# A change to a kernel

A Trainium2 kernel in raw Bass. Each change is traced through the code before it is run; then its result is given, and at the end why.

## The inputs

From the reference program:

~~~python
kernel_name = 'mk_seq_preln_d4_jaxref_r8_6b16f7'
~~~

The reference program's inputs, by name, type and shape:

~~~text
L0_attn_x: float32 [8, 512, 128]
L0_attn_Wq: float32 [128, 128]
L0_attn_Wk: float32 [128, 64]
L0_attn_Wv: float32 [128, 64]
L0_attn_memory: float32 [64, 64]
L0_attn_memory_norm: float32 [64]
L0_attn_memory_weight: float32 [1]
L0_ffn_gate_v: float32 [8, 128]
L0_ffn_gate_g: float32 [8]
L0_ffn_gate_b: float32 [8]
L0_ffn_w1_v: float32 [8, 512, 128]
L0_ffn_w1_g: float32 [8, 512]
L0_ffn_b1: float32 [8, 512]
L0_ffn_w2_v: float32 [8, 128, 512]
L0_ffn_w2_g: float32 [8, 128]
L0_ffn_b2: float32 [8, 128]
L1_attn_qK: float32 [128, 128]
L1_attn_qV: float32 [128, 128]
L1_attn_kK: float32 [128, 128]
L1_attn_kV: float32 [128, 128]
L1_attn_vK: float32 [128, 128]
L1_attn_vV: float32 [128, 128]
L1_attn_pK: float32 [128, 128]
L1_attn_pV: float32 [128, 128]
L1_attn_fK: float32 [512, 128]
L1_attn_fV: float32 [512, 128]
L1_ffn_Wg: float32 [128, 6]
L1_ffn_bg: float32 [6]
L1_ffn_W1: float32 [6, 128, 256]
L1_ffn_b1: float32 [6, 256]
L1_ffn_W2: float32 [6, 256, 128]
L1_ffn_b2: float32 [6, 128]
L2_attn_fw_in_w: float32 [512, 128]
L2_attn_fw_conv_w: float32 [256, 1, 4]
L2_attn_fw_conv_b: float32 [256]
L2_attn_fw_xproj_w: float32 [40, 256]
L2_attn_fw_dt_w: float32 [256, 8]
L2_attn_fw_dt_b: float32 [256]
L2_attn_fw_Alog: float32 [256, 16]
L2_attn_fw_Dp: float32 [256]
L2_attn_fw_out_w: float32 [128, 256]
L2_attn_bw_in_w: float32 [512, 128]
L2_attn_bw_conv_w: float32 [256, 1, 4]
L2_attn_bw_conv_b: float32 [256]
L2_attn_bw_xproj_w: float32 [40, 256]
L2_attn_bw_dt_w: float32 [256, 8]
L2_attn_bw_dt_b: float32 [256]
L2_attn_bw_Alog: float32 [256, 16]
L2_attn_bw_Dp: float32 [256]
L2_attn_bw_out_w: float32 [128, 256]
L2_attn_proj_w: float32 [128, 256]
L2_attn_proj_b: float32 [128]
L2_attn_ln_w: float32 [128]
L2_attn_ln_b: float32 [128]
L2_ffn_gate_W: float32 [128, 8]
L2_ffn_W1: float32 [8, 128, 64]
L2_ffn_b1: float32 [8, 64]
L2_ffn_W2: float32 [8, 64, 128]
L2_ffn_b2: float32 [8, 128]
L2_ffn_Ws1: float32 [128, 64]
L2_ffn_bs1: float32 [64]
L2_ffn_Ws2: float32 [64, 128]
L2_ffn_bs2: float32 [128]
L2_ffn_route_scale: float32 []
L3_attn_Wq: float32 [128, 128]
L3_attn_Wk: float32 [128, 128]
L3_attn_Wv: float32 [128, 128]
L3_ffn_gate_w: float32 [16, 128]
L3_ffn_expert_bias: float32 [16]
L3_ffn_w_gate: float32 [16, 128, 128]
L3_ffn_w_up: float32 [16, 128, 128]
L3_ffn_w_down: float32 [16, 128, 128]
L3_ffn_shared_gate_w: float32 [128, 128]
L3_ffn_shared_up_w: float32 [128, 128]
L3_ffn_shared_down_w: float32 [128, 128]
~~~

## The kernel

This version passes the check below. Parts that the changes do not touch are left out, as marked.

~~~python
from contextlib import ExitStack
import concourse.bass as bass
from concourse import mybir
F32 = mybir.dt.float32
BF16 = mybir.dt.bfloat16
ALU = mybir.AluOpType
ACT = mybir.ActivationFunctionType
AX = mybir.AxisListType
P = 128
NB = 8
L = 512
T = NB * L
NT = T // P
TC = L // P
D = 128
# ... lines 16 to 33 left out
    S.pending, S.clears, S.n_cleared = [], [], len(clears)
# ... lines 35 to 73 left out
def layer_norm(nc, S, src, dst, aside=None, affine=None):
# ... lines 75 to 77 left out
    S.pending, S.clears, S.primes = [], [], []
# ... lines 79 to 82 left out
    with ExitStack() as ctx:
        def sb(name, shape, dt=F32):
            return ctx.enter_context(nc.sbuf_tensor(f"ln_{name}{call}", shape, dt))
# ... lines 86 to 196 left out
def layer_norm_twice(nc, S, src, once, twice):
# ... lines 198 to 200 left out
    S.pending, S.primes = [], []
    clears, S.clears = S.clears, []
# ... lines 203 to 206 left out
    with ExitStack() as ctx:
        def sb(name, shape, dt=F32):
            return ctx.enter_context(nc.sbuf_tensor(f"ln2_{name}{call}", shape, dt))
# ... lines 210 to 306 left out
def mixture(nc, S, f):
    E, EG, K, kind = f.E, f.EG, f.K, f.kind
    U, R, LAG = len(f.units), 4, 2
# ... lines 310 to 325 left out
    S.pending, S.clears, S.primes = [], [], []
# ... lines 327 to 330 left out
    with ExitStack() as ctx:
        def sb(name, shape, dt=F32):
            return ctx.enter_context(nc.sbuf_tensor(f"{f.name}_{name}", shape, dt))
        def ps(name, shape):
            return ctx.enter_context(nc.psum_tensor(f"{f.name}_{name}", shape, F32))
# ... lines 336 to 350 left out
        spread = ps("spread", [P, 2, L])
# ... lines 352 to 477 left out
        def _(act):
# ... lines 479 to 485 left out
            def copy_gates(c):
                act.wait_ge(f.turned_done, c + 1)
                nc.scalar.activation(gates_b[:, chunk(c)], turned[:, :, :].rearrange("p t n -> p (t n)"),
                                     ACT.Copy).then_inc(f.turned_copied, 1)
# ... lines 490 to 523 left out
        def _(dve):
# ... lines 525 to 603 left out
            def add(c):
# ... lines 605 to 608 left out
                nc.vector.tensor_tensor(S.x[:, chunk(c)], S.x[:, chunk(c)], y[:, :], ALU.add).then_inc(f.added, 1)
# ... lines 610 to 699 left out
    S.at = s
# ... lines 701 to 732 left out
def attend(nc, S, a):
# ... lines 734 to 736 left out
    with ExitStack() as ctx:
        def sb(name, shape, dt=F32):
            return ctx.enter_context(nc.sbuf_tensor(f"{a.name}_{name}", shape, dt))
        def ps(name, shape):
            return ctx.enter_context(nc.psum_tensor(f"{a.name}_{name}", shape, F32))
# ... lines 742 to 759 left out
        if a.causal:
            SPAN = [[(0, 0, L), (L, P, L - P)], [(0, 2 * P, 2 * P), (2 * P, 3 * P, P)]]
        else:
            SPAN = [[(0, 0, L), (L, 0, L)]] * 2
# ... lines 764 to 783 left out
        def _(sp):
# ... lines 785 to 800 left out
            def body(b, A, B, k):
                first = isinstance(b, int) and b == 0
# ... lines 803 to 882 left out
        def _(pe):
# ... lines 884 to 905 left out
            def scores_of_keys(bb, w, j, k):
# ... lines 907 to 912 left out
                for kt in range(2):
                    col, first, wide = SPAN[kp][kt]
# ... lines 915 to 921 left out
            def products(bb, w, k, kt):
# ... lines 923 to 929 left out
                col, first, wide = SPAN[kp][kt]
# ... lines 931 to 969 left out
        def _(act):
# ... lines 971 to 977 left out
            def evacuate(bb, g):
# ... lines 979 to 981 left out
                nc.scalar.activation(pv_sb[g % 2][:, :], pv[:, :], ACT.Copy).then_inc(s.evacuated, 1)
# ... lines 983 to 1040 left out
    S.pj = s
    S.setup_primes += [(s.copied, 3), (s.q_parts, 2), (s.k_parts, 2), (s.stored[0], STORES), (s.stored[1], STORES)]
def layer0_attention(nc, S, inp, f):
# ... lines 1044 to 1047 left out
    with ExitStack() as ctx:
        def sb(name, shape, dt=F32):
            return ctx.enter_context(nc.sbuf_tensor(f"p0_{name}", shape, dt))
# ... lines 1051 to 1066 left out
def layer0_project(nc, S, a, w, f):
# ... lines 1068 to 1071 left out
    sigma, summed, inverted, widened, spread_inv, retrieved, num_copied, merged = (
        sem(f"m0_{n}") for n in ("sigma", "den", "inverted", "widened", "spread", "num", "num_copied", "merged"))
    step, k_step = sem("m0_step"), sem("m0_k_step")
    squared, counted, rooted, gained, listed, copied_out = (
        sem(f"m0_wn_{n}") for n in ("squared", "summed", "rooted", "gained", "diagonal", "spread"))
# ... lines 1077 to 1082 left out
    with ExitStack() as ctx:
        def sb(name, shape, dt=F32):
            return ctx.enter_context(nc.sbuf_tensor(f"p0_{name}", shape, dt))
        def ps(name, shape):
            return ctx.enter_context(nc.psum_tensor(f"p0_{name}", shape, F32))
# ... lines 1088 to 1099 left out
        num, spread, den = ps("num", [P, L]), ps("spread", [P, L]), ps("den", [P, TC, 2])
# ... lines 1101 to 1178 left out
        def _(act):
            act.wait_ge(w.loaded, w.count)
            nc.scalar.activation(S.w_mem[:, :], S.w_mem[:, :], ACT.Sigmoid).then_inc(opened, 1)
            def copy_num(c):
# ... lines 1183 to 1185 left out
                nc.scalar.activation(num_f[:, :], num[:, :], ACT.Copy).then_inc(num_copied, 1)
            def widen(c):
# ... lines 1188 to 1190 left out
                nc.scalar.activation(inv_w[:, :, :, :], inv_t[:, :, :].rearrange("p t (g o) -> p t g o", o=1)
                                     .to_broadcast([P, TC, 2, KV]), ACT.Copy).then_inc(widened, 1)
            for c in range(NB):
# ... lines 1194 to 1196 left out
                nc.scalar.activation(qf[k][:, :], q_ps, ACT.Copy).then_inc(s.copied, 1)
# ... lines 1198 to 1204 left out
                nc.scalar.activation(qp[k][:, 0, :], qf[k][:, :], ACT.Copy).then_inc(rounded, 1)
# ... lines 1206 to 1208 left out
                nc.scalar.activation(kf[k][:, :], k_ps[0:KV, :], ACT.Copy).then_inc(s.copied, 1)
                act.wait_ge(s.copied, 3 * c + 5)
                nc.scalar.activation(kp[k][:, 0, :], kf[k][:, :], ACT.Copy).then_inc(k_rounded, 1)
                act.wait_ge(s.projected, 3 * c + 3)
                nc.scalar.activation(vf[k][:, :, :], v_ps[:, :, 0:KV], ACT.Copy).then_inc(s.copied, 1)
# ... lines 1214 to 1239 left out
        def _(dve):
# ... lines 1241 to 1248 left out
            def elu(c):
# ... lines 1250 to 1258 left out
                nc.vector.scalar_tensor_tensor(out=sg[:, :], in0=sg[:, :], scalar=-2.0, in1=high[k][:, :],
                                               op0=ALU.mult, op1=ALU.add).then_inc(sigma, 1)
# ... lines 1261 to 1265 left out
            def merge(c):
# ... lines 1267 to 1269 left out
                nc.vector.scalar_tensor_tensor(out=S.x[:, chunk(c)], in0=inv[:, :], scalar=S.w_mem[:, 0:1],
                                               in1=S.x[:, chunk(c)], op0=ALU.mult, op1=ALU.add).then_inc(merged, 1)
# ... lines 1272 to 1300 left out
def combine(nc, S, a, dst, weight=None):
# ... lines 1302 to 1304 left out
    spread, multiplied = sem(f"{nm}_spread"), sem(f"{nm}_multiplied")
    with ExitStack() as ctx:
        num = ctx.enter_context(nc.sbuf_tensor(f"{nm}_num", [P, 4, L], F32))
        den = ctx.enter_context(nc.sbuf_tensor(f"{nm}_den", [P, L], F32))
# ... lines 1309 to 1327 left out
        def _(pe):
            pe.wait_ge(picked, 2)
            pe.wait_ge(inverse, 1)
            for b in range(NB):
                if b >= 4:
                    pe.wait_ge(multiplied, b - 3)
                nc.tensor.matmul(inv[:, b % 4, :], pick[:, b, :], den[:, :], start=True, stop=True).then_inc(spread, 1)
        @block.vector
        def _(dve):
            dve.wait_ge(den_loaded, 16)
            nc.vector.reciprocal(den[:, :], den[:, :]).then_inc(inverse, 1)
            for b in range(NB):
                dve.wait_ge(num_loaded[b % 4], 16 * (b // 4 + 1))
                dve.wait_ge(spread, b + 1)
# ... lines 1342 to 1344 left out
                else:
# ... lines 1346 to 1348 left out
                    nc.vector.scalar_tensor_tensor(out=to, in0=num[:, b % 4, :], scalar=weight, in1=to,
                                                   op0=ALU.mult, op1=ALU.add).then_inc(multiplied, 1)
# ... lines 1351 to 1363 left out
    S.pt = s
    S.setup_primes += [(s.expd, 2), (s.turned, 4), (s.taken, 2), (s.summed, 2), (s.merged, 1)]
def pattention(nc, S, name, src, keys, values, groups, a=None, merge=None):
# ... lines 1367 to 1371 left out
    first = [sum(groups[:g]) for g in range(ng)]
    scale = float(D) ** -0.5
# ... lines 1374 to 1377 left out
    with ExitStack() as ctx:
        def sb(n, shape, dt=F32):
            return ctx.enter_context(nc.sbuf_tensor(f"{name}_{n}", shape, dt))
        def ps(n, shape):
            return ctx.enter_context(nc.psum_tensor(f"{name}_{n}", shape, F32))
# ... lines 1383 to 1491 left out
        def _(act):
            def take(c, n):
# ... lines 1494 to 1501 left out
                nc.scalar.activation((qf, kf, vf)[n][k][:, :], outs[n][:, :], ACT.Copy).then_inc(pj.copied, 1)
            for u in range(NT + 2):
                if u < NT:
                    act.wait_ge(s.negated, t0 + u + 1)
                    act.wait_ge(s.turned, t0 + u + 1)
                    for g in range(ng):
                        last = nc.scalar.activation(
                            prob[:, u % 4, first[g]:first[g] + groups[g], :],
                            sc[:, u % 2, first[g] * P:(first[g] + groups[g]) * P].rearrange("p (n m) -> p n m", m=P),
# ... lines 1511 to 1513 left out
                if u >= 2:
# ... lines 1515 to 1520 left out
                    nc.scalar.activation(turned[k][:, :, (v % 4) * P:(v % 4 + 1) * P],
                                         tp[:, v % 2, 0:nt * P].rearrange("p (n m) -> p n m", m=P),
                                         ACT.Copy).then_inc(s.taken, 1)
# ... lines 1524 to 1529 left out
        def _(dve):
# ... lines 1531 to 1537 left out
            def norm(u):
# ... lines 1539 to 1541 left out
                for g in range(ng):
                    p = prob[:, u % 4, first[g]:first[g] + groups[g], :]
# ... lines 1544 to 1580 left out
def layer1_attention(nc, S, inp):
    a = new_attention(nc, S, "a1", 16, True)
    s = S.pt
    with ExitStack() as ctx:
        def sb(n, shape, dt=F32):
            return ctx.enter_context(nc.sbuf_tensor(f"a1_{n}", shape, dt))
        g = sb("g", [D, T])
        keys, fkeys, pkeys = sb("keys", [D, 3 * P]), sb("fkeys", [D, 4 * P]), sb("pkeys", [D, P])
        values, fvalues, pvalues = sb("values", [P, 3, D]), sb("fvalues", [P, 4, D]), sb("pvalues", [P, D])
# ... lines 1590 to 1594 left out
        S.pending = [(dst, src, s.loaded) for dst, src in loads] + S.pending
# ... lines 1596 to 1599 left out
        def kept(n, shape, dt=F32):
            return held.enter_context(nc.sbuf_tensor(f"a1q_{n}", shape, dt))
# ... lines 1602 to 1607 left out
        def merge_inner(dve, c, y):
            nc.vector.tensor_tensor(g[:, chunk(c)], S.h[:, chunk(c)], y, ALU.add).then_inc(s.merged, 1)
# ... lines 1610 to 1612 left out
        def merge_outer(dve, c, y):
            nc.vector.tensor_tensor(g[:, chunk(c)], g[:, chunk(c)], y, ALU.add).then_inc(s.merged, 1)
            dve.wait_ge(s.merged, s.merged_base + c + 2)
            nc.vector.tensor_tensor(S.x[:, chunk(c)], S.x[:, chunk(c)], g[:, chunk(c)], ALU.add)
        s.merged_base = NB
        pattention(nc, S, "a1f", S.h, fkeys[:, :], [fvalues[:, n, :] for n in range(4)], [4], merge=merge_outer)
LOG1P = ((1.0091787943684127, 1.1116931889027009), (-0.08503787137606685, 3.273833261641785),
         (-1.43055840539456, 2.7158022586526567), (-2.329466773006516, 0.4346164918572432))
LOG1P_SCALE = 0.0051261021233726485
def layer2_mamba(nc, S, inp):
    sem = S.sem
    INNER, STATES, RANK, TAPS = 2 * D, 16, D // 16, 4
    H2 = INNER // P
    UNITS = 2 * NB
    LAG = 3
    BY_POOL = (2, 4, 6, 11, 13, 15)
    COPY_AT = {3: 2, 5: 4, 11: 11, 14: 13, 15: 15}
# ... lines 1630 to 1636 stand in the diff
        width = 0
        for name, n in (("in", 2 * INNER), ("xproj", H2 * (96 + RANK)), ("out", H2 * D), ("dt_b", H2),
                        ("conv_b", H2), ("Dp", H2), ("Alog", H2 * STATES)):
            cols[name] = (width, width + n)
            width += n
# ... lines 1642 to 1648 left out
        neg_a = [sb(f"neg_a{d}", [P, H2 * STATES]) for d in range(2)]
        shifts = sb("shifts", [P, len(LOG1P)])
# ... lines 1651 to 1655 left out
        S.pending += [(proj[:, :, :].rearrange("p k c -> p (k c)"), inp["a2_projT"], loaded),
                      (small[:, :], inp["a2_smallT"], loaded)]
        bank = ctx.enter_context(nc.psum_tensor("a2_bank", [P, 2, L], F32))
        conv_done = sem("a2_conv_done")
        def pe_conv(b, d, k, taps_now=tuple(reversed(range(TAPS)))):
            for j in taps_now:
                shift = TAPS - 1 - j
                n = L - shift
                dst, src = (bank[:, k, shift:L], S.h[:, bass.ds(b * L, n)]) if d == 0 else (bank[:, k, 0:n], S.h[:, bass.ds(b * L + shift, n)])
# ... lines 1665 to 1667 left out
                last.then_inc(conv_done, 1)
        class Prepare:
            def vector(self, dve, c):
                if c == 0:
                    for q, (shift, _) in enumerate(LOG1P):
# ... lines 1673 to 1678 stand in the diff
                        for k in range(H2):
                            nc.vector.tensor_scalar(diag[d][:, k, :], S.ident[:, :], w(d, "Dp")[:, k:k + 1], None,
                                                    ALU.mult)
                if c == NB:
                    dve.wait_ge(prepared, 2)
# ... lines 1684 to 1693 left out
            def gpsimd(self, pool):
                pool.wait_ge(loaded, 8 * 16)
                for d in range(2):
                    nc.gpsimd.tensor_tensor(
                        taps[d][:, :, :], taps[d][:, :, :],
                        w(d, "in")[:, 0:INNER].rearrange("p (o c) -> p o c", o=1).to_broadcast([P, TAPS, INNER]),
                        ALU.mult).then_inc(scaled, 1)
        layer_norm(nc, S, S.x, S.h, Prepare())
        with ExitStack() as inner:
            def si(n, shape, dt=F32):
                return inner.enter_context(nc.sbuf_tensor(f"a2_{n}", shape, dt))
            capped_a = [si(f"capped_a{d}", [P, H2, STATES]) for d in range(2)]
# ... lines 1706 to 1710 left out
            spread = si("spread", [P, 4, 4, L])
# ... lines 1712 to 1716 left out
            du = inner.enter_context(nc.psum_tensor("a2_du", [P, H2, L], F32))
            drive = inner.enter_context(nc.psum_tensor("a2_drive", [P, H2, L], F32))
            bc_rows = nc.dram_tensor("a2_bc_rows", (2, 2 * STATES, L), F32).ap()
# ... lines 1720 to 1729 left out
            drive_done, scanned, g_done, g_used = (sem(f"a2_{n}") for n in ("drive_done", "scanned", "g_done", "g_used"))
            last_product = sem("a2_last_product")
            gated_done, o_summed, o_done, p_summed, p_done = (
                sem(f"a2_{n}") for n in ("gated_done", "o_summed", "o_done", "p_summed", "p_done"))
            MOST = 3.0e38
            def wait(eng, s, value):
                if not isinstance(value, int) or value > 0:
                    eng.wait_ge(s, value)
            def h_of(b, off=0, n=L):
                return S.h[:, bass.ds(b * L + off, n)]
            def out_of(b):
                return h_of(b)
            def pe_gate_sum(U, d, n):
                if STATES * U + n + 1 == STATES * UNITS:
                    nc.tensor.wait_ge(last_product, 1)
                else:
                    nc.tensor.wait_ge(g_done, STATES * U + n + 1)
                if n == 0:
                    wait(nc.tensor, gated_done, U)
                    for k in range(H2):
                        nc.tensor.matmul(y[:, k, :], diag[d][:, k, :], u[:, d, k, :], start=True, stop=False)
                for k in range(H2):
                    last = nc.tensor.matmul(y[:, k, :], S.ident[:, :], g[:, n % 8, k, :], start=False,
                                            stop=(n == STATES - 1))
                last.then_inc(g_used, 1)
            def pe_out(U, d):
                nc.tensor.wait_ge(gated_done, U + 1)
                for k in range(H2):
                    lo = cols["out"][0] + k * D
                    last = nc.tensor.matmul(bank[:, 0, :], pack[d][:, lo:lo + D], gated[:, k, :],
                                            start=(k == 0), stop=(k == H2 - 1))
# ... lines 1761 to 1768 stand in the diff
                    nc.tensor.wait_ge(u_done, 2 * V + n + 1)
                    nc.tensor.matmul(bank[:, k, :], pack[d][:, INNER + k * P:INNER + (k + 1) * P], h_of(b),
                                     start=True, stop=True).then_inc(z_done, 1)
            def pe_xproj(d, V):
                nc.tensor.wait_ge(sz_done, 2 * V + 1)
                for k in range(H2):
                    lo = cols["xproj"][0] + k * (96 + RANK)
                    last = nc.tensor.matmul(bank[0:96 + RANK, 1, :], pack[d][:, lo:lo + 96 + RANK], u[:, d, k, :],
                                            start=(k == 0), stop=(k == H2 - 1))
                last.then_inc(xproj_done, 1)
            def pe_dpre(d, V):
                nc.tensor.wait_ge(sz_done, 2 * V + 2)
                nc.tensor.wait_ge(xp_copied, V + 1)
                for k in range(H2):
                    nc.tensor.matmul(bank[:, k, :], dt_w[d][96:, k * P:(k + 1) * P], xp[96:, :],
                                     start=True, stop=True).then_inc(dpre_done, 1)
            def pe_unit(b, d, first, last_unit, ahead=True, projects=True):
                U = 2 * b + d
                nb, nd = (b, 1) if d == 0 else (b + 1, 0)
                for n in range(STATES):
# ... lines 1789 to 1792 left out
                    elif not first:
                        pe_gate_sum(U - 1, 1 - d, STATES - LAG + n)
                    if not last_unit:
                        if n == 2:
                            nc.tensor.wait_ge(soft_read, 2 * U + 1)
                            wait(nc.tensor, o_done, U - 1)
                            wait(nc.tensor, p_done, b - 1 if d == 0 else b)
                        if n in (2, 3):
                            pe_conv(nb, nd, 0, (3, 2) if n == 2 else (1, 0))
                        if n == 5:
                            pe_z(nb, nd, U + 1)
                        if n == 6:
                            pe_xproj(nd, U + 1)
                        if n == 7:
                            pe_dpre(nd, U + 1)
                    if n == 13 and not first:
                        if not last_unit:
                            nc.tensor.wait_ge(delta_done, U + 2)
                        pe_out(U - 1, 1 - d)
                    if n in (14, 15) and ahead:
                        if n == 14:
                            nc.tensor.wait_ge(delta_done, U + 2)
                        pe_conv(b + 1, d, 1, (3, 2) if n == 14 else (1, 0))
            def act_silu(d, V, between=lambda: None):
                wait(nc.scalar, g_used, STATES * (V - 1))
                for n, k in enumerate((1, 0)):
                    nc.scalar.wait_ge(conv_done, 2 * V + n + 1)
                    nc.scalar.activation(u[:, d, k, :], bank[:, k, :], ACT.Silu, bias=w(d, "conv_b")[:, k:k + 1]
                                         ).then_inc(u_done, 1)
                between()
                for n, k in enumerate((1, 0)):
                    nc.scalar.wait_ge(z_done, 2 * V + n + 1)
                    nc.scalar.activation(sz[:, d, k, :], bank[:, k, :], ACT.Silu).then_inc(sz_done, 1)
            def act_copy_xproj(V):
                nc.scalar.wait_ge(xproj_done, V + 1)
                wait(nc.scalar, rows_stored, 16 * V)
                wait(nc.scalar, dpre_done, 2 * V)
                nc.scalar.activation(xp[:, :], bank[0:96 + RANK, 1, :], ACT.Copy).then_inc(xp_copied, 1)
            def act_soft(d, V):
                wait(nc.scalar, delta_done, V)
                for k in range(H2):
                    nc.scalar.wait_ge(dpre_done, 2 * V + k + 1)
                    nc.scalar.activation(soft_t[:, k, :], bank[:, k, :], ACT.Abs, bias=w(d, "dt_b")[:, k:k + 1])
                    wait(nc.scalar, capped, V)
                    nc.scalar.activation(soft_r[:, k, :], bank[:, k, :], ACT.Relu, bias=w(d, "dt_b")[:, k:k + 1],
# ... lines 1838 to 1841 left out
            def act_square(V, q):
                wait(nc.scalar, multiplied, len(LOG1P) * (V - 1) + q)
                nc.scalar.activation(bank[:, :, :], soft_t[:, :, :], ACT.Square, bias=shifts[:, q:q + 1]
                                     ).then_inc(squared, 1)
            def act_first_squares():
                for q in range(len(LOG1P)):
                    for k in range(H2):
                        wait(nc.scalar, half_multiplied, H2 * (q - 1) + k + 1)
                        nc.scalar.activation(bank[:, k, :], soft_t[:, k, :], ACT.Square, bias=shifts[:, q:q + 1]
                                             ).then_inc(half_squared, 1)
            def act_decay(U, d, n):
                wait(nc.scalar, scanned, H2 * (STATES * U + n - 3))
# ... lines 1854 to 1857 left out
            def act_du(V):
                nc.scalar.wait_ge(du_pooled, V + 1)
                wait(nc.scalar, drive_done, H2 * (STATES * V - 1))
                nc.scalar.activation(du[:, :, :], du_s[:, :, :], ACT.Copy).then_inc(du_done, 1)
            def act_drive(U, d, m):
                i, s = BY_POOL.index(m), STATES * U + m
                nc.scalar.wait_ge(pd_done, len(BY_POOL) * U + i + 1)
                for k in range(H2):
# ... lines 1866 to 1871 stand in the diff
                nc.scalar.wait_ge(capped, U + 1)
                nc.scalar.wait_ge(delta_done, U + 1)
                for n in range(STATES):
                    if n == 0:
                        act_decay(U, d, 0)
                    if n < STATES - 1:
                        act_decay(U, d, n + 1)
                    if n in COPY_AT:
                        act_drive(U, d, COPY_AT[n])
                    if n == 6 and last_unit:
                        act_drive(U, d, 6)
                    if n == 2 and d == 1 and projects:
                        nc.scalar.wait_ge(p_summed, b)
# ... lines 1885 to 1890 stand in the diff
                    if n == 7:
                        act_copy_xproj(U + 1)
                    if n == 8:
                        act_soft(nd, U + 1)
                    if 9 <= n < 9 + len(LOG1P):
# ... lines 1896 to 1901 stand in the diff
                    nc.vector.wait_ge(soft_done, V + 1)
                else:
                    nc.vector.wait_ge(multiplied, len(LOG1P) * (V - 1) + q)
                nc.vector.scalar_tensor_tensor(bank[:, :, :] if q == len(LOG1P) - 1 else delta[:, d, :, :],
                                               bank[:, :, :], LOG1P[q][1],
                                               soft_t[:, :, :] if q == 0 else delta[:, d, :, :], ALU.add, ALU.mult
                                               ).then_inc(multiplied, 1)
            def dve_cap(d, V):
                nc.vector.wait_ge(soft_read, 2 * V + 2)
                chain = Chain(nc.vector, cap_step, 3 * V)
                chain(nc.vector.tensor_scalar(ceiling[:, :, :], ceiling[:, :, :], 1.0, MOST, ALU.add, ALU.min))
                chain(nc.vector.reciprocal(ceiling[:, :, :], ceiling[:, :, :]))
                chain(nc.vector.tensor_scalar(ceiling[:, :, :], ceiling[:, :, :], -2.0 ** 125, None, ALU.mult))
                for k in range(H2):
                    last = nc.vector.tensor_scalar(capped_a[d][:, k, :], neg_a[d][:, k * STATES:(k + 1) * STATES],
                                                   ceiling[:, k, :], None, ALU.max)
                last.then_inc(capped, 1)
            def dve_first_factors():
                for q in range(len(LOG1P)):
                    for k in range(H2):
# ... lines 1922 to 1926 left out
                        nc.vector.scalar_tensor_tensor(bank[:, k, :] if q == len(LOG1P) - 1 else delta[:, 0, k, :],
                                                       bank[:, k, :], LOG1P[q][1],
                                                       soft_t[:, k, :] if q == 0 else delta[:, 0, k, :],
                                                       ALU.add, ALU.mult).then_inc(half_multiplied, 1)
            def dve_delta(d, V):
                if V == 0:
                    nc.vector.wait_ge(half_multiplied, H2 * len(LOG1P))
                else:
                    nc.vector.wait_ge(multiplied, len(LOG1P) * V)
                nc.vector.scalar_tensor_tensor(delta[:, d, :, :], bank[:, :, :], LOG1P_SCALE, soft_r[:, :, :],
                                               ALU.mult, ALU.add).then_inc(delta_done, 1)
            def dve_drive(U, n):
                s, pair = STATES * U + n, n // 2
                if n == 0:
                    nc.vector.wait_ge(du_done, U + 1)
                if n % 2 == 0:
# ... lines 1943 to 1952 stand in the diff
                wait(nc.vector, g_used, s - 7)
                way = slice(None) if d == 0 else slice(None, None, -1)
                for k in range(H2):
                    nc.vector.wait_ge(drive_done, H2 * s + k + 1)
                    to = drive[:, k, way] if s == STATES * UNITS - 1 else g[:, n % 8, k, way]
                    nc.vector.tensor_tensor_scan(to, decay[:, n % 4, k, way],
                                                 drive[:, k, way], 0.0, ALU.mult, ALU.add).then_inc(scanned, 1)
            def dve_last_product():
                n = STATES - 1
                nc.vector.wait_ge(scanned, H2 * STATES * UNITS)
                nc.vector.tensor_tensor(g[:, n % 8, :, :], drive[:, :, :],
                                        spread[:, n // 2 % 4, 2 + n % 2:3 + n % 2, :].to_broadcast([P, H2, L]),
                                        ALU.mult).then_inc(last_product, 1)
            def dve_gated(U, d):
# ... lines 1967 to 1976 stand in the diff
                for n in range(STATES):
                    dve_drive(U, n)
# ... lines 1979 to 1993 stand in the diff
                    nc.gpsimd.wait_ge(du_pooled, U + 1)
                nc.gpsimd.wait_ge(spread_loaded[pair % 4], 16 * (2 * U + pair // 4 + 1))
                if i >= 2:
                    nc.gpsimd.wait_ge(drive_done, H2 * (STATES * U + BY_POOL[i - 2] + 1))
                else:
                    wait(nc.gpsimd, drive_done, H2 * (STATES * (U - 1) + BY_POOL[i - 2] + 1))
                nc.gpsimd.tensor_tensor(pd[:, (len(BY_POOL) * d + i) % 2, :, :], du_s[:, :, :],
                                        spread[:, pair % 4, m % 2:m % 2 + 1, :].to_broadcast([P, H2, L]),
                                        ALU.mult).then_inc(pd_done, 1)
            def pool_du(V, d):
                nc.gpsimd.wait_ge(delta_done, V + 1)
                nc.gpsimd.wait_ge(u_done, 2 * V + 2)
                wait(nc.gpsimd, pd_done, len(BY_POOL) * V)
                wait(nc.gpsimd, du_done, V)
                nc.gpsimd.tensor_tensor(du_s[:, :, :], delta[:, d, :, :], u[:, d, :, :], ALU.mult).then_inc(du_pooled, 1)
            def pool_unit(b, d, last_unit=False):
# ... lines 2010 to 2013 left out
                for n in range(STATES):
                    s, pair = STATES * U + n, n // 2
                    if n == STATES - 3 and not last_unit:
                        pool_du(U + 1, 1 - d)
                    if last_unit and n == STATES - 1:
                        continue
                    if n % 2 == 0:
                        nc.gpsimd.wait_ge(spread_loaded[pair % 4], 16 * (2 * U + pair // 4 + 1))
                    nc.gpsimd.wait_ge(scanned, H2 * (s + 1))
                    nc.gpsimd.tensor_tensor(g[:, n % 8, :, :], g[:, n % 8, :, :],
                                            spread[:, pair % 4, 2 + n % 2:3 + n % 2, :].to_broadcast([P, H2, L]),
# ... lines 2025 to 2027 left out
            def sp_unit(b, d):
                U = 2 * b + d
                nc.sync.wait_ge(xp_copied, U + 1)
                wait(nc.sync, g_done, STATES * (U - 1))
                nc.sync.dma_start(bc_rows[d], xp[0:2 * STATES, :]).then_inc(rows_stored, 16)
                nc.sync.wait_ge(rows_stored, 16 * (U + 1))
                for pair in range(STATES // 2):
                    wait(nc.sync, g_done, STATES * U + 2 * pair - 6)
                    nc.sync.dma_start(spread[:, pair % 4, :, :].rearrange("p r n -> p (r n)"),
                                      bc_rows[d, 4 * pair:4 * pair + 4, :].rearrange("(o r) n -> o (r n)", o=1)
                                      .to_broadcast([P, 4 * L])).then_inc(spread_loaded[pair % 4], 16)
# ... lines 2039 to 2045 left out
            def _(pe):
# ... lines 2047 to 2052 left out
                pe_unit(0, 1, False, False, True, False)
                for b in range(1, NB - 1):
                    pe_unit(b, 0, False, False)
                    pe_unit(b, 1, False, False)
                pe_unit(NB - 1, 0, False, False, False)
                pe_unit(NB - 1, 1, False, True, False)
                for n in range(STATES - LAG, STATES):
                    pe_gate_sum(UNITS - 1, 1, n)
                pe_out(UNITS - 1, 1)
                pe_project(NB - 1, UNITS - 1)
            @block.scalar
            def _(act):
                act_silu(0, 0, lambda: None)
                nc.scalar.activation(early[:, :], S.eps[:, 0:1], ACT.Exp)
                act_copy_xproj(0)
                act_soft(0, 0)
                act_first_squares()
                act_unit(0, 0, True, False)
                act_unit(0, 1, False, False, False)
                for b in range(1, NB - 1):
                    act_unit(b, 0, False, False)
# ... lines 2074 to 2079 stand in the diff
            def _(dve):
                dve_cap(0, 0)
                dve_first_factors()
                dve_delta(0, 0)
                dve.wait_ge(delta_done, 1)
                dve.wait_ge(u_done, 2)
                nc.vector.tensor_tensor(du[:, :, :], delta[:, 0, :, :], u[:, 0, :, :], ALU.mult).then_inc(du_done, 1)
                dve_unit(0, 0, True, False)
                dve_unit(0, 1, False, False)
                for b in range(1, NB - 1):
                    dve_unit(b, 0, False, False)
                    dve_unit(b, 1, False, False)
                dve_unit(NB - 1, 0, False, False)
# ... lines 2093 to 2099 stand in the diff
                pool_unit(0, 0)
                pool_unit(0, 1)
                for b in range(1, NB - 1):
                    pool_unit(b, 0)
                    pool_unit(b, 1)
                pool_unit(NB - 1, 0)
                pool_unit(NB - 1, 1, True)
        layer_norm(nc, S, S.h, S.h, affine=(small[:, 1:2], small[:, 2:3]))
MASKED_PROB = 1e-9
def layer3_attention(nc, S, inp):
    sem = S.sem
    scale = float(D) ** -0.5
# ... lines 2112 to 2114 left out
    with ExitStack() as ctx:
        def sb(n, shape, dt=F32):
            return ctx.enter_context(nc.sbuf_tensor(f"a3_{n}", shape, dt))
        wq, wk, wv = sb("wq", [D, D]), sb("wk", [D, D]), sb("wv", [D, D])
# ... lines 2119 to 2133 left out
        bank = ctx.enter_context(nc.psum_tensor("a3_bank", [P, 8, L], F32))
        block = ctx.enter_context(nc.Block())
        def over_pair(lo):
            return bank[:, lo:lo + 2, :].rearrange("p o (b w) -> p (o b) w", w=P)
# ... lines 2138 to 2143 left out
        def over_batches(col):
            return col.rearrange("p (o w) -> p o w", o=1).to_broadcast([P, NB, P])
# ... lines 2146 to 2231 left out
        def _(act):
            def copy(group):
                at = groups.index(group)
                act.wait_ge(projected, at + 1)
                nc.scalar.activation(tiles[group[0]][:, int(group[1]), :, :], out(at), ACT.Copy).then_inc(copied, 1)
# ... lines 2237 to 2261 left out
        def _(dve):
# ... lines 2263 to 2272 left out
            def invert(n):
# ... lines 2274 to 2276 left out
                chain(nc.vector.tensor_reduce(total[:, n % 2, :], e[:, n % 4, :, :].rearrange("p b w -> p w b"),
                                              AX.X, ALU.add))
                nc.vector.reciprocal(total[:, n % 2, :], total[:, n % 2, :]).then_inc(inverted, 1)
            def add(i):
                dve.wait_ge(summed, i + 1)
                x = S.x[:, :].rearrange("p (b s) -> p b s", s=L)[:, :, i * P:(i + 1) * P]
                nc.vector.tensor_tensor(x, x, out(i), ALU.add).then_inc(added, 1)
            nc.vector.memset(const[:, :], MASKED_PROB).then_inc(constant, 1)
            centre(0)
            for n in range(N):
# ... lines 2287 to 2289 left out
                if n == N - 2:
                    add(0)
            for i in range(1, TC):
                add(i)
        @block.gpsimd
        def _(pool):
            def sum_later():
                pool.wait_ge(copied, len(groups))
                nc.gpsimd.tensor_tensor(rest_v[1][:, :, :], v[:, 2, :, :], v[:, 3, :, :], ALU.add).then_inc(later, 1)
                pool.wait_ge(later, 1)
                nc.gpsimd.tensor_tensor(rest_v[0][:, :, :], v[:, 1, :, :], rest_v[1][:, :, :],
                                        ALU.add).then_inc(later, 1)
# ... lines 2302 to 2320 left out
def new_mixture(S, name, kind, E, EG, K, func, units, factor=1.0, prep_steps=0):
# ... lines 2322 to 2347 left out
def across(src, n, lo=0):
    return src[lo:lo + n].rearrange("(o n) -> o n", o=1).to_broadcast([P, n])
# ... lines 2350 to 2352 left out
def load_b2(S, f, b2, src, E, shared=None):
# ... lines 2354 to 2359 left out
def mixture_0(S, inp, sb):
    E, HT = 8, 4
    f = new_mixture(S, "f0", "mask", E, E, 2, ACT.Silu, E * HT)
    f.w1, f.w2 = sb("f0_w1", [P, E * HT * P]), sb("f0_w2", [P, E * HT * D])
    router, b1 = sb("f0_router", [D, E]), sb("f0_b1", [P, E * HT])
    f.norms, f.gains, rb = sb("f0_norms", [P, 48]), sb("f0_gains", [P, 48]), sb("f0_rb", [P, E])
    b2 = sb("f0_b2", [96, D])
# ... lines 2367 to 2376 left out
    f.units = [Unit(f.w1[:, u * P:(u + 1) * P], f.w2[:, u * D:(u + 1) * D], S.sel[:, u // HT, :], u // HT,
                    bias=b1[:, u:u + 1], scale=f.norms[:, u:u + 1]) for u in range(E * HT)]
    return f
def mixture_1(S, inp, sb):
    E, HT = 6, 2
    f = new_mixture(S, "f1", "softmax", E, E, 2, ACT.Gelu, E * HT)
    w1, w2 = sb("f1_w1", [P, E * HT * P]), sb("f1_w2", [P, E * HT * D])
    router, b1, rb, b2 = sb("f1_router", [D, E]), sb("f1_b1", [P, E * HT]), sb("f1_rb", [P, E]), sb("f1_b2", [96, D])
# ... lines 2385 to 2391 left out
    f.units = [Unit(w1[:, u * P:(u + 1) * P], w2[:, u * D:(u + 1) * D], S.sel[:, u // HT, :], u // HT,
                    bias=b1[:, u:u + 1]) for u in range(E * HT)]
    return f
def mixture_2(S, inp, sb):
# ... lines 2396 to 2411 left out
    spread = [S.sel_pair[:, u, :] for u in range(E // 2)] + [S.sel[:, E, :]]
# ... lines 2413 to 2429 left out
def build(nc, inp, out, stages):
    S = State()
    with ExitStack() as ctx:
        def sb(name, shape, dt=F32):
            return ctx.enter_context(nc.sbuf_tensor(name, shape, dt))
# ... lines 2435 to 2439 left out
        S.sem = sem
        S.pending, S.clears, S.primes, S.setup_primes = [], [], [], []
        S.ln_calls = 0
        S.x = sb("x", [D, T])
        S.h = sb("h", [D, T])
        S.ones, S.mean_w, S.eps = sb("ones", [P, P]), sb("mean_w", [P, P]), sb("eps", [P, 1])
        S.ident, S.ident_b = sb("ident", [P, P]), sb("ident_b", [P, P], BF16)
        S.sel, S.sel_pair = sb("sel", [96, SELW, P], BF16), sb("sel_pair", [96, 4, P], BF16)
        S.x_loaded, S.setup_step, S.cleared = sem("x_loaded"), sem("setup_step"), sem("cleared")
        S.stored, S.passed = sem("stored"), sem("passed")
        S.ln_mean, S.ln_centered, S.ln_squared, S.ln_var = (sem(f"ln_{n}") for n in ("mean", "centered", "squared", "var"))
        S.ln_std, S.ln_rstd, S.ln_rows, S.ln_spread = (sem(f"ln_{n}") for n in ("std", "rstd", "rows", "spread"))
        S.ln_normed, S.ln_step, S.ln_turned, S.ln_split = (sem(f"ln_{n}") for n in ("normed", "step", "turned", "split"))
        n_lasting = len(handles)
        first = ExitStack()
        def sb_first(name, shape, dt=F32):
            return first.enter_context(nc.sbuf_tensor(name, shape, dt))
# ... lines 2457 to 2460 left out
        S.w_mem, S.w_dot = sb("w_mem", [P, 1]), sb("w_dot", [P, 1])
# ... lines 2462 to 2471 left out
        def sb_middle(name, shape, dt=F32):
            return middle.enter_context(nc.sbuf_tensor(name, shape, dt))
# ... lines 2474 to 2485 left out
        last = ExitStack()
        def sb_last(name, shape, dt=F32):
            return last.enter_context(nc.sbuf_tensor(name, shape, dt))
# ... lines 2489 to 2564 left out
~~~

## The check

Each version is built for the chip and then run in the instruction-level simulator with its race detector on. The run must end, and the outputs must be finite and agree with the reference within bounds. A version can fail by a data race, a semaphore race, a deadlock, NaN or inf, wrong values, a read of memory that it has not written, or a refusal by the build. The simulator fills memory that was never written with NaN and refuses most reads of bytes that still belong to an earlier tile.

## Change 1, to the kernel above

~~~diff
--- before.py
+++ after.py
@@ -1630,7 +1630,7 @@
     with ExitStack() as ctx:
         def sb(n, shape, dt=F32):
             return ctx.enter_context(nc.sbuf_tensor(f"a2_{n}", shape, dt))
-        proj, small = sb("proj", [P, H2, D]), sb("small", [P, 3])
+        proj, small, proj_both = sb("proj", [P, H2, D]), sb("small", [P, 3]), sb("proj_both", [P, D])
         loaded, prepared, limited, scaled = (
             sem(f"a2_{n}") for n in ("loaded", "prepared", "limited", "scaled"))
         cols = {}
@@ -1673,6 +1673,7 @@
                         nc.vector.memset(shifts[:, q:q + 1], shift)
                 if c == 6:
                     dve.wait_ge(loaded, 8 * 16)
+                    nc.vector.tensor_tensor(proj_both[:, :], proj[:, 0, :], proj[:, 1, :], ALU.add)
                     for d in range(2):
                         nc.vector.tensor_scalar(w(d, "Alog"), w(d, "Alog"), 88.0, None, ALU.min).then_inc(limited, 1)
                     for d in range(2):
@@ -1761,8 +1762,9 @@
                 last.then_inc(o_summed, 1)
             def pe_project(b, U):
                 nc.tensor.wait_ge(o_done, U + 1)
+                nc.tensor.matmul(bank[:, 0, :], proj_both[:, :], h_of(b), start=True, stop=False)
                 for d in range(2):
-                    last = nc.tensor.matmul(bank[:, 0, :], proj[:, d, :], o[:, d, :], start=(d == 0), stop=(d == 1))
+                    last = nc.tensor.matmul(bank[:, 0, :], proj[:, d, :], o[:, d, :], start=False, stop=(d == 1))
                 last.then_inc(p_summed, 1)
             def pe_z(b, d, V):
                 for n, k in enumerate((1, 0)):
@@ -1866,6 +1868,10 @@
                     nc.scalar.wait_ge(scanned, H2 * (s - 1) + k + 1)
                     nc.scalar.activation(drive[:, k, :], pd[:, (len(BY_POOL) * d + i) % 2, k, :], ACT.Copy
                                          ).then_inc(drive_done, 1)
+            def act_o(b, d, U):
+                nc.scalar.wait_ge(o_summed, U + 1)
+                wait(nc.scalar, p_summed, b)
+                nc.scalar.activation(o[:, d, :], bank[:, 0, :], ACT.Copy).then_inc(o_done, 1)
             def act_unit(b, d, first, last_unit, projects=True):
                 U = 2 * b + d
                 nd = 1 - d
@@ -1885,6 +1891,8 @@
                         nc.scalar.activation(out_of(b - 1), bank[:, 0, :], ACT.Identity, bias=small[:, 0:1]
                                              ).then_inc(p_done, 1)
                     if last_unit:
+                        if n == STATES - 1:
+                            act_o(b, 0, U - 1)
                         continue
                     if n == 6:
                         act_silu(nd, U + 1, lambda: act_drive(U, d, 6))
@@ -1896,6 +1904,8 @@
                         act_square(U + 1, n - 9)
                     if n == STATES - 1:
                         act_du(U + 1)
+                        if not first:
+                            act_o(b if d == 1 else b - 1, nd, U - 1)
             def dve_factor(d, V, q):
                 nc.vector.wait_ge(squared, len(LOG1P) * (V - 1) + q + 1)
                 if q == 0:
@@ -1943,10 +1953,10 @@
                     nc.vector.wait_ge(spread_loaded[pair % 4], 16 * (2 * U + pair // 4 + 1))
                 if n in BY_POOL:
                     return
-                for k in range(H2):
-                    wait(nc.vector, scanned, H2 * (s - 1) + k + 1)
-                    nc.vector.tensor_tensor(drive[:, k, :], du[:, k, :], spread[:, pair % 4, n % 2, :], ALU.mult
-                                            ).then_inc(drive_done, 1)
+                wait(nc.vector, scanned, H2 * s)
+                nc.vector.tensor_tensor(drive[:, :, :], du[:, :, :],
+                                        spread[:, pair % 4, n % 2:n % 2 + 1, :].to_broadcast([P, H2, L]),
+                                        ALU.mult).then_inc(drive_done, H2)
             def dve_scan(U, d, n):
                 s = STATES * U + n
                 nc.vector.wait_ge(decay_done, s + 1)
@@ -1967,10 +1977,6 @@
                 nc.vector.wait_ge(g_used, STATES * (U + 1))
                 wait(nc.vector, o_summed, U)
                 nc.vector.tensor_tensor(gated[:, :, :], y[:, :, :], sz[:, d, :, :], ALU.mult).then_inc(gated_done, 1)
-            def dve_o(b, d, U):
-                nc.vector.wait_ge(o_summed, U + 1)
-                wait(nc.vector, p_summed, b)
-                nc.vector.tensor_tensor(o[:, d, :], bank[:, 0, :], h_of(b), ALU.add).then_inc(o_done, 1)
             def dve_unit(b, d, first, last_unit):
                 U = 2 * b + d
                 nd = 1 - d
@@ -1979,15 +1985,16 @@
                     if n == 3 and not first:
                         dve_gated(U - 1, nd)
                     if not last_unit:
-                        if 10 <= n < 10 + len(LOG1P):
+                        if n in (12, 13):
+                            dve_factor(nd, U + 1, n - 10)
+                        if n == 13:
+                            dve_delta(nd, U + 1)
+                    dve_scan(U, d, n)
+                    if not last_unit:
+                        if n in (10, 11):
                             dve_factor(nd, U + 1, n - 10)
                         if n == 10:
                             dve_cap(nd, U + 1)
-                        if n == 9 + len(LOG1P):
-                            dve_delta(nd, U + 1)
-                    dve_scan(U, d, n)
-                    if n == STATES - 1 and not first:
-                        dve_o(b if d == 1 else b - 1, nd, U - 1)
             def pool_drive(U, d, m):
                 i, pair = BY_POOL.index(m), m // 2
                 if i == 0:
@@ -2074,6 +2081,7 @@
                     act_unit(b, 1, False, False)
                 act_unit(NB - 1, 0, False, False)
                 act_unit(NB - 1, 1, False, True)
+                act_o(NB - 1, 1, UNITS - 1)
                 act.wait_ge(p_summed, NB)
                 nc.scalar.activation(out_of(NB - 1), bank[:, 0, :], ACT.Identity, bias=small[:, 0:1]).then_inc(p_done, 1)
             @block.vector
@@ -2093,7 +2101,6 @@
                 dve_unit(NB - 1, 1, False, True)
                 dve_last_product()
                 dve_gated(UNITS - 1, 1)
-                dve_o(NB - 1, 1, UNITS - 1)
             @block.gpsimd
             def _(pool):
                 pool_du(0, 0)
~~~

### Trace

1. The diff, hunk by hunk.
 - SBUF tensor `proj_both` [P, D] fp32 is added.
 - DVE at c == 6 writes it as `proj[:, 0, :]` + `proj[:, 1, :]`.
 - `pe_project` gains a first matmul of `proj_both` with `h_of(b)` into `bank[:, 0, :]`. The other two become start=False.
 - `act_o` is new: ACT copies `bank[:, 0, :]` to `o[:, d, :]`, with semaphores `o_summed`, `p_summed`, `o_done`.
 - `act_unit` calls `act_o` at n == 15, in both the last-unit and the ordinary branch.
 - `dve_drive` becomes one instruction over both halves, waiting `scanned` H2*s and adding H2 to `drive_done`.
 - `dve_o` goes, with its waits on `o_summed` and `p_summed`. In `dve_unit`, factors 0 and 1 and the cap move after the scan, and the delta stays at n = 13.
 - The tail `dve_o(NB - 1, 1, UNITS - 1)` moves to ACT as `act_o`.

2. Algebra. Formerly o_d = out_d + h, projected as the sum of W_d o_d. Now o_d = out_d, and the h part is (W_0 + W_1) h. The sums agree. The first matmul starts the group and the two that follow accumulate in the same bank, with nothing between them on the queue.

3. Is `proj_both` written before PE reads it? `dve.wait_ge(loaded, 8 * 16)` precedes the add, and `proj` is in the `loaded` list. The add carries no increment. DVE later increments `limited` and, within the unit code, `gated_done`, which PE awaits in `pe_out` before any `pe_project`. VectorE's queue is strict FIFO by the Trainium skill's TensorE page, so an increment from a much later DVE op stands behind this write. `gated_done` closes it.

4. Does PE's new read of `h_of(b)` collide with the write of `out_of(b)`, the same bytes? ACT writes it only after `nc.scalar.wait_ge(p_summed, b)` (for batch b - 1), and `p_summed` is raised by the last matmul of that project. Matmuls complete in program order, so the h read is finished. Closed.

5. The merged drive. `du` is PSUM and `spread` is SBUF, so there is one PSUM input. The output is fp32 in PSUM, and the same broadcast stands in `dve_last_product`. At s = 0 the wait is skipped. At s = 1 it asks `scanned` 2, both scans of state 0. `drive_done` jumps 0 to 2, where `dve_scan` asks 2*s + 1 and 2*s + 2, both met. After an ACT drive (n = 2, adds of 1) state 3 starts from `scanned` 2*3, so increments from the two engines never overlap. `act_du` asks 2*(16V - 1): DVE's drive 14 brings exactly that.
 The Trainium skill speaks of compute semaphores rising by 1. It gives this as a rule of use and shows no refusal of 2, so a small doubt about the build remains.

6. Does the new DVE order deadlock? In an ordinary unit:
 - DVE scan 10 needs decay 10 (ACT n = 9) and its own drive 10.
 - Factor 0 needs square 0 (ACT n = 9).
 - ACT n = 10: decay 11, then square 1, which needs factor 0.
 - ACT n = 11: decay 12, `act_drive` 11 (needs scan 10), then square 2, which needs factor 1.
 - DVE scan 11 needs drive 11, which comes before square 2 on ACT; factor 1 follows it.
 - DVE n = 12: factor 2 then scan 12. ACT n = 12: square 3 after factor 2.
 - DVE n = 13: factor 3, delta, scan 13. ACT n = 14 does drive 13, which needs scan 12.
 No cycle appears. At ACT n = 15, `act_du` needs `pool_du`, which needs `delta_done`. Then `act_o` needs `o_summed` U, from `pe_out(U - 1)` at PE n = 13, which needs `delta_done` U + 2 and `gated_done` U. None of these needs `act_o`.

7. The first and middle uses of `o` and bank 0. Unit 1: `act_o(0, 0, 0)` asks `o_summed` 1 and makes `o_done` 1. PE in unit 2 at n == 2 asks `wait(nc.tensor, o_done, U - 1)` = 1 before `pe_conv` writes bank 0. Unit 14: `act_o(6, 1, 13)` makes `o_done` 14, and `pe_project(6, 13)` asks 14 before writing bank 0. The caller of that project is left out, but `p_summed` 7 is asked by ACT at n == 2 of unit 15. For `o` reuse, `wait(nc.scalar, p_summed, b)` stands before each copy.

8. The last unit, U = 15. PE skips the n == 2 block because of `if not last_unit`. At n = 13 it runs `pe_out(14, 0)`, raising `o_summed` to 15. After the loop come `pe_gate_sum` for n = 13 to 15, then `pe_out(15, 1)`, which writes `bank[:, 0, :]` again. Its only wait is `nc.tensor.wait_ge(gated_done, U + 1)`, that is 16.
 Between these two writes something must read the first result. Before the change it was `dve_o(7, 0, 14)` on DVE after scan 15, with `dve_gated(15, 1)` behind it on the same queue, so `gated_done` 16 implied the read was over.

9. Does `gated_done` 16 still imply it? The reader is now `act_o(b, 0, U - 1)` at n == 15 on ACT. Going back from `gated_done` 16:
 - `dve_gated(15, 1)` waits `g_used` 256 and `o_summed` 15, both from PE.
 - `g_used` 256 needs `last_product`, which needs `scanned` 512.
 - The last scan needs `drive_done` 512 and `decay_done` 256.
 - Those come from `act_drive(U, d, 15)` at n = 15 and `act_decay` for state 15 at n = 14.
 In the n = 15 pass the `COPY_AT` line runs before `if last_unit:`, so `act_drive` precedes `act_o` on ACT. The chain therefore leaves ACT one instruction too early.

10. Is there another edge? `act_o` raises `o_done` to 15. The PE tail first reads `o_done` in `pe_project(NB - 1, UNITS - 1)`, asking 16, after `pe_out(15, 1)` has been issued. DVE and Pool have no printed wait on `o_done`. `pe_gate_sum` waits only on `g_done`, `last_product` and, at n = 0, `gated_done`. `pe_out` is printed whole, and so is the tail. So PE's write of bank 0 and ACT's read of bank 0 are unordered. If they overlapped, the PSUM page's rule on two engines in one bank and quadrant would apply. ACT would likely win in time, since scan, product, gate sum and gating lie between, but that is timing and not an edge.

11. The tail copy `act_o(7, 1, 15)` asks `o_summed` 16 and `p_summed` 7, and makes `o_done` 16. Then PE projects and ACT waits `p_summed` 8. That part is ordered.

12. Weighing. The algebra, the merged drive and the reordered factors hold. The one fault is in the last unit: `pe_out(15, 1)` overwrites `bank[:, 0, :]` with no wait that covers `act_o(7, 0, 14)`. It is missing on every schedule, so a detector that follows semaphore edges should report it, though the values would likely be right. The forecast is a data race on PSUM. The remaining doubt is whether the detector judges by edges or by actual overlap.

Verdict before the run: it fails with a data race (chance of passing: 22 in 100).

### Result

The version failed with a data race.

~~~text
PsumBankConflict: PSUM bank conflict (core 0): PE WRITE(a2_bank) and the earlier Activation READ(a2_bank) both use PSUM bank 0, partitions 0-31, and nothing orders them: the earlier instruction is Activation instruction #2352 and engine PE is only synchronized with Activation instructions through #2351.
Prior Instruction I-26262 : ACT Activation wait:S[a2_p_summed]>=7 out=[dt.float32@a2_o_set:[[1024, 128], [1, 512]]] in=[dt.float32@a2_bank_set:[[1024, 128], [1, 512]], 0, 1, 0] func=ActivationFunctionType.Copy  update:S[a2_o_done]++1
Current Instruction I-24350 :  PE Matmult wait:S[a2_gated_done]>=16 out=[dt.float32@a2_bank_set:[[1024, 128], [1, 512]]] in=[dt.float32@a2_gated_set:[[1024, 128], [1, 512]], dt.float32@a2_pack1_set+720:[[1014, 128], [1, 128]]] start_tensor_calc=True stop_tensor_calc=False tile_size=(128, 128) tile_position=(0, 0) 
~~~

## Trying a fix

Steps 8 to 10 found this. PE's Matmult waiting for `a2_gated_done` 16 is `pe_out(15, 1)`; Activation #2352, waiting for `a2_p_summed` 7, is `act_o(7, 0, 14)`. Synchronization through #2351 stops one instruction short. PE's tail needs a wait for `o_done` 15, the count that copy brings.

~~~diff
--- before.py
+++ after.py
@@ -2066,4 +2066,5 @@
                 for n in range(STATES - LAG, STATES):
                     pe_gate_sum(UNITS - 1, 1, n)
+                pe.wait_ge(o_done, UNITS - 1)
                 pe_out(UNITS - 1, 1)
                 pe_project(NB - 1, UNITS - 1)
~~~

`act_o(7, 0, 14)` raises `o_done` to 15, so the overwrite follows its read. It needs only `o_summed` 15 and `p_summed` 7, both raised by earlier PE work, so no cycle forms. The increment to 16 comes after `o_summed` 16, hence after the new wait. Ordinary units already wait on `o_done` at n == 2. What remains is a hidden fault in the tail, or values moved by the new summing order; both look unlikely. Chance of passing: 93 in 100.

The patched version passed the check.

The run confirms the cure: PE's last overwrite now waits for ACT's copy, nothing of the change is given up, and the order added is only the missing one; the version was not run on a chip. It also settles values and the tail in the simulator. "It needs only `o_summed` 15 and `p_summed` 7" leaves out that `act_o` also stands behind `act_drive(15, 1, 15)` on ACT's queue; that work does not need the last `pe_out`, so no cycle forms.

## Why change 1 failed

The removed `dve_o` protected the bank: it stood ahead of `dve_gated(15, 1)` on DVE's queue, so the wait for `gated_done` covered its read too.

The rule that two engines' accesses to one bank and partitions must be ordered is the message's. The Trainium skill's PSUM page says an actual overlap raises `PSUM_COLLISION` and corrupts reads, so the missing edge is real on a chip. Whether the two would overlap is not run.

The trace in hindsight. The forecast was right. Steps 9 and 10 decided it and hold: the first found that the chain "leaves ACT one instruction too early", and the second ruled out another edge. Step 7 noted that the caller of `pe_project` is left out, and the finding does not rest on it.

The result settles step 12's doubt: the detector reports a missing edge ("nothing orders them"). The patched version keeps `.then_inc(drive_done, H2)`, so step 5's doubt about an increment of 2 is settled for this build and simulator only. The trace named no second fault, and the patched version showed none.

To carry over. When an access moves from one engine's queue to another, list what the old queue order implied to the next conflicting access of the same bytes or PSUM bank, and trace that access's waits back to see whether they cover the moved access in its new place, the last iteration and tail included.
